# A change to a kernel

A Trainium2 kernel in raw Bass. Each change is traced through the code before it is run; then its result is given, and at the end why.

## The inputs

From the reference program:

~~~python
kernel_name = 'mk_xattn_ffn_d1_seqx_r8_e52e14'
~~~

The reference program's inputs, by name, type and shape:

~~~text
x: float32 [32, 56, 128]
ctx_1024: float32 [32, 1500, 128]
L0_xattn_Wq: float32 [128, 128]
L0_xattn_Wk: float32 [128, 128]
L0_xattn_Wv: float32 [128, 128]
L0_xattn_gru_wih: float32 [384, 128]
L0_xattn_gru_whh: float32 [384, 128]
L0_xattn_gru_bih: float32 [384]
L0_xattn_gru_bhh: float32 [384]
L0_xattn_slot_norm_w: float32 [128]
L0_xattn_input_norm_w: float32 [128]
L0_ffn_router_w: float32 [8, 128]
L0_ffn_w1: float32 [8, 512, 128]
L0_ffn_w2: float32 [8, 128, 512]
~~~

## The kernel

This version passes the check below. Parts that the changes do not touch are left out, as marked.

~~~python
from contextlib import ExitStack
import numpy as np
import concourse.bass as bass
from concourse import mybir
from concourse.alu_op_type import AluOpType as ALU
ACT = mybir.ActivationFunctionType
F32, F16 = mybir.dt.float32, mybir.dt.float16
AX_X = mybir.AxisListType.X
BATCH, SLOTS, D = 32, 56, 128
TOKENS = 1500
TP = 125
TPE = TP + 1
CHUNKS = TOKENS // TP
HALF = CHUNKS // 2
HI, LO = 0, 1
ITERS = 3
PAIR = 8
NPAIR = BATCH // PAIR
GROUP = 2
NG = PAIR // GROUP
GW = GROUP * SLOTS
PW = PAIR * SLOTS
ROWS = 2 * SLOTS
RT = PW // ROWS
STEPS = ITERS * PAIR
GSTEPS = ITERS * NG
RAW = 3
BANK = 512
TILE_TURNS = 2 * BANK // D
# ... lines 30 to 38 left out
CTX_UP, QK_UP, ATTN_UP, W_UP = 64.0, 64.0, 2.0 ** 15, 64.0
# ... lines 40 to 42 left out
def slot_attention_moe(nc, x, ctx, wq, wk, wv, wih, whh, bih, bhh, slot_w, input_w, router, w1, w2, out):
    with ExitStack() as stack:
        def sb(name, shape, dt=F32):
            return stack.enter_context(nc.sbuf_tensor(name, shape, dt))
        def psum(name, shape):
            return stack.enter_context(nc.psum_tensor(name, shape, F32))
        def sem(name):
            return stack.enter_context(nc.semaphore(name))
        ctx_raw = sb("ctx_raw", [128, RAW, CHUNKS, D])
        ctx_rows = sb("ctx_rows", [128, PAIR, 2, CHUNKS, D], F16)
# ... lines 53 to 55 left out
        ctx_rstd = sb("ctx_rstd", [128, 2, CHUNKS])
        soft = sb("soft", [128, 4, CHUNKS, SLOTS])
        attn = sb("attn", [128, 3, 2, CHUNKS, SLOTS], F16)
        top = sb("top", [128, 2, CHUNKS])
        rden = sb("rden", [128, 2, CHUNKS])
        h = sb("h", [128, NG, GW])
        q_rows = sb("q_rows", [GW, D])
        qk = sb("qk", [128, NG, 2, GW], F16)
        h_sq = sb("h_sq", [128, GW])
        h_ms = sb("h_ms", [GW, 1])
# ... lines 66 to 73 stand in the diff
        npre = sb("npre", [128, GW])
        x_in = sb("x_in", [ROWS, RT, D])
        acc = sb("acc", [ROWS, RT, D])
        normed = sb("normed", [ROWS, RT, D])
        stats = sb("stats", [ROWS, RT, 6])
        mv = sb("mv", [ROWS, RT, 2])
        row_var = sb("row_var", [ROWS, RT])
        row_rstd = sb("row_rstd", [ROWS, RT])
        ycols = sb("ycols", [128, PW])
        ycols16 = sb("ycols16", [128, 2, PW], F16)
# ... lines 84 to 95 left out
        wx_t = sb("wx_t", [128, 3 * D])
        wh_t = sb("wh_t", [128, 3 * D])
        wqk = sb("wqk", [128, D])
        vec_raw = sb("vec_raw", [8, D])
        vec = sb("vec", [128, 8])
        key_scale = sb("key_scale", [128, 1])
        value_scale = sb("value_scale", [128, 1])
        half_rz = sb("half_rz", [128, 2])
        ident = sb("ident", [128, 128])
        ones = sb("ones", [128, 128])
        ident16 = sb("ident16", [128, 128], F16)
        ones16 = sb("ones16", [128, 128], F16)
        half_col = sb("half_col", [128, 1])
        h_eps = sb("h_eps", [GW, 1])
        half_bhn = sb("half_bhn", [128, 1])
# ... lines 111 to 123 left out
        score_ps = psum("score_ps", [128, 4, 512])
        upd_ps = psum("upd_ps", [128, 2, 512])
        gru_ps = psum("gru_ps", [128, 2, 512])
# ... lines 127 to 131 left out
        ctx_loaded = [sem(f"ctx_loaded{r}") for r in range(RAW)]
        x_loaded, out_stored = sem("x_loaded"), sem("out_stored")
        setup_mm, setup_copied = sem("setup_mm"), sem("setup_copied")
        wtile_turned, wtile_copied = sem("wtile_turned"), sem("wtile_copied")
        squared, ssq_ready, ctx_scaled = sem("squared"), sem("ssq_ready"), sem("ctx_scaled")
        rows_hi_ready, rows_ready, ctx_turned = sem("rows_hi_ready"), sem("rows_ready"), sem("ctx_turned")
        cols_turned = [sem(f"cols_turned{b}") for b in range(PAIR)]
        cols_by_dve, cols_by_act = sem("cols_by_dve"), sem("cols_by_act")
        scores_ready, max_ready, shift_ready = sem("scores_ready"), sem("max_ready"), sem("shift_ready")
        exp_ready, den_ready, rden_ready = sem("exp_ready"), sem("den_ready"), sem("rden_ready")
        den_scaled, inv_ready, r_ghn_ready = sem("den_scaled"), sem("inv_ready"), sem("r_ghn_ready")
        soft_ready, attn_hi_ready, attn_ready = sem("soft_ready"), sem("attn_hi_ready"), sem("attn_ready")
        upd_ready, upd_normed = sem("upd_ready"), sem("upd_normed")
        gates_mm, gates_tanh, npre_ready = sem("gates_mm"), sem("gates_tanh"), sem("npre_ready")
        cand_ready, h_ready = sem("cand_ready"), sem("h_ready")
        h_squared = sem("h_squared")
        h_ms_ready, h_rstd_ready = sem("h_ms_ready"), sem("h_rstd_ready")
        q_turned = sem("q_turned")
# ... lines 150 to 155 stand in the diff
        y_hi_ready, y_split = sem("y_hi_ready"), sem("y_split")
        wtile_hi = sem("wtile_hi")
        normed_ready, normed_turned, cols_ready = sem("normed_ready"), sem("normed_turned"), sem("cols_ready")
        logits_ready, router_shift, router_exp = sem("logits_ready"), sem("router_shift"), sem("router_exp")
# ... lines 160 to 167 stand in the diff
        def tile_done_at(n):
            t, rest = divmod(n - LAG - GROUP - 1, GROUP)
            t -= GSTEPS - NG
            return t if 0 <= t < RT and rest == 0 else None
        def nth(i, per, n):
            return i * per + n
        def wait(eng, semaphore, value):
            eng.wait_ge(semaphore, value)
        def wait_reuse(eng, semaphore, i, per, n):
            if n >= 1:
                eng.wait_ge(semaphore, nth(i, per, n))
        class Chain:
# ... lines 180 to 182 left out
                self.base, self.count = base, 0
            def link(self, ins):
                self.count += 1
# ... lines 186 to 191 stand in the diff
        QUERIES_AT, TURN_Q_AT = 5 * HC + 1, 6 * HC + 3
        def early_at(n):
            b, rest = divmod(n - STEPS, GROUP)
            return b if 0 <= b < EARLY and rest == 0 else None
        ROUNDS = STEPS + LAG + 1
        def gates_at(n):
            gs, rest = divmod(n - LAG - 1, GROUP)
            return gs if 0 <= gs < GSTEPS and rest == 0 else None
        def slots_at(n):
            return gates_at(n - 1)
        def queries_at(n):
            m, rest = divmod(n + 2, GROUP)
            return m if rest == 0 and NG <= m < GSTEPS else None
        def up_home(n):
            return (score_ps if n % 4 < 2 else upd_ps)[:, n % 2, 0:PW]
        def cand_home(gs):
            return upd_ps[:, gs % 2, 2 * GW:3 * GW]
        def z_cand_home(gs):
            return upd_ps[:, gs % 2, 3 * GW:4 * GW]
# ... lines 211 to 289 left out
        def _(pe):
            def turn_ctx(j, b, t):
# ... lines 292 to 298 left out
                bank = upd_ps[:, n % 2, :].bitcast(F16)
                for k in range(TILE_TURNS):
                    part, c = divmod(TILE_TURNS * t + k, CHUNKS)
                    mm = pe.transpose(bank[:, k * D:(k + 1) * D], ctx_rows[:, b, part, c, :], ident16[:, :])
                mm.then_inc(ctx_turned, 1)
            def turn_normed(n):
                wait(pe, normed_ready, n)
                for t in range(RT):
                    mm = pe.transpose(gru_ps[:, 1, t * ROWS:(t + 1) * ROWS], normed[:, t, :],
                                      ident[0:ROWS, 0:ROWS])
                mm.then_inc(normed_turned, RT)
            def turn_slots(i, t):
                wait(pe, h_ready, nth(i, GSTEPS, GSTEPS - NG + t + 1))
                wait_reuse(pe, x1_ready, i, RT, t)
                pe.transpose(gru_ps[0:ROWS, 1, t * D:(t + 1) * D], h[:, t, :], ident[:, :]).then_inc(h_turned, 1)
            def turn_ffn_input(i, t):
# ... lines 315 to 322 stand in the diff
                wait_reuse(pe, qk_ready, i, GSTEPS, m)
                pe.matmul(gru_ps[0:GW, 1, SSQ_COL], h_sq[:, :], ones[:, 0:1], start=True, stop=True)
                pe.matmul(gru_ps[0:GW, 1, Q_COLS], h[:, g, :], wqk[:, :], start=True, stop=True).then_inc(q_mm, 1)
            def first_queries(i):
                wait(pe, h_squared, nth(i, GSTEPS, NG))
                for m in range(NG):
                    pe.matmul(gru_ps[0:GW, 0, m:m + 1], ycols[:, m * GW:(m + 1) * GW], ones[:, 0:1], start=True, stop=True)
                for m in range(NG):
                    mm = pe.matmul(gru_ps[0:GW, 1, m * D:(m + 1) * D], h[:, m, :], wqk[:, :], start=True, stop=True)
                mm.then_inc(q_mm, NG)
            def turn_first_q(i):
                wait(pe, q_ready, nth(i, GSTEPS, NG))
                for m in range(NG):
                    mm = pe.transpose(gru_ps[:, 0, m * GW:(m + 1) * GW], normed[:, m, :], ident[0:GW, 0:GW])
                mm.then_inc(q_turned, NG)
            def turn_q(i, m):
                wait(pe, q_ready, nth(i, GSTEPS, m + 1))
                pe.transpose(gru_ps[:, 1, QT_COLS], q_rows[:, :], ident[0:GW, 0:GW]).then_inc(q_turned, 1)
            def scores(i, s):
                b, g = s % PAIR, (s // GROUP) % NG
                if s % GROUP == 0:
                    wait(pe, qk_ready, nth(i, GSTEPS, s // GROUP + 1))
                if s < PAIR:
                    if i == 0:
                        wait(pe, cols_by_dve, b + 1)
                        wait(pe, cols_by_act, 2 * (b + 1))
                    else:
                        wait(pe, cols_turned[b], nth(i - 1, DMA, DMA))
                if s >= 3:
                    wait(pe, rden_ready, nth(i, STEPS, s - 2))
                else:
                    wait_reuse(pe, shift_ready, i, STEPS, s - 1)
                for c in range(CHUNKS):
                    o = (c % HALF) * SLOTS
                    for n, (cp, qp) in enumerate(PRODUCTS):
                        mm = pe.matmul(score_ps[:, 2 * (s % 2) + c // HALF, o:o + SLOTS], ctx_cols[:, b, cp, c, :],
# ... lines 359 to 394 stand in the diff
                e, c = divmod(n, HC)
                wait_reuse(pe, hid_ready, i, CH, n - 3)
                for k, (wp, yp) in enumerate(PRODUCTS):
                    mm = pe.matmul(up_home(n), w1_t[:, wp, e, c * D:(c + 1) * D], ycols16[:, yp, :],
                                   start=(k == 0), stop=(k == 2))
                mm.then_inc(up_ready, 1)
            def down(i, n):
# ... lines 402 to 405 left out
                for t in range(RT):
                    for k, (hp, wp) in enumerate(PRODUCTS):
                        mm = pe.matmul(score_ps[:, 2 + e % 2, t * D:(t + 1) * D],
# ... lines 409 to 431 left out
            for k in range(1, PREP):
                if 0 <= k - 2 < PAIR:
                    turn_ctx(0, k - 2, 2)
                for t in (2 * k - 2, 2 * k - 1):
                    if t < 2 * WTILES:
# ... lines 437 to 439 left out
                        for c in range(HC):
                            mm = pe.transpose(score_ps[:, t % 4, c * D:(c + 1) * D], stage[:, t % 2, c, :], ident[:, :])
                        mm.then_inc(wtile_turned, 1)
# ... lines 443 to 446 left out
                    first_queries(0)
                if k == 6:
                    turn_first_q(0)
# ... lines 450 to 484 stand in the diff
                    if n >= DOWN_LAG:
                        down(i, n - DOWN_LAG)
                    if more and n == 4 * HC + 2:
                        turn_normed(nth(i + 1, LNT_PER, RT))
                    if more and n == QUERIES_AT:
                        first_queries(i + 1)
                    if more and n == TURN_Q_AT:
# ... lines 492 to 499 left out
        def _(act):
            def square_ctx(j, b):
                wait(act, ctx_loaded[b % RAW], nth(j, 2 * DMA * raw_uses(b), 2 * DMA * (b // RAW + 1)))
                nc.scalar.activation(squares(b), ctx_raw[0:TP, b % RAW], ACT.Square, scale=1.0 / CTX_UP)\
                    .then_inc(squared, 1)
# ... lines 505 to 510 left out
            def copy_cols(dst, bank, n):
                wait(act, normed_turned, n)
                nc.scalar.copy(dst, bank[:, 0:PW]).then_inc(cols_ready, 1)
# ... lines 514 to 550 left out
            for k in range(1, PREP):
# ... lines 552 to 557 left out
                for t in (2 * k - 2, 2 * k - 1):
                    if t < 2 * WTILES:
                        act.wait_ge(wtile_turned, t + 1)
                        w = w1_t if t < WTILES else w2_t
                        nc.scalar.mul(w[:, HI, t % WTILES, :], score_ps[:, t % 4, :], W_UP).then_inc(wtile_hi, 1)
                if k - 1 < PAIR:
                    copy_turned(0, k - 1, 1)
                if k == 2:
                    wait(act, cols_ready, nth(0, LN_PER, 1))
                    first_square_h(0)
                if k == 3:
                    first_sum_of_squares(0)
                if k == 5:
# ... lines 571 to 617 stand in the diff
                def hid_hi(n):
                    wait(act, gelu_ready, nth(i, CH, n + 1))
                    wait_reuse(act, down_ready, i, CH, n - HRING + 1)
                    nc.scalar.copy(hidden[:, n % HRING, HI, 0:PW], up_home(n)).then_inc(hid_hi_ready, 1)
                for n in range(CH):
                    wait(act, up_ready, nth(i, CH, n + 1))
                    nc.scalar.activation(up_home(n), up_home(n), ACT.Gelu, scale=1.0 / W_UP).then_inc(gelu_ready, 1)
# ... lines 625 to 627 left out
                    if more:
# ... lines 629 to 634 left out
                        if n == QUERIES_AT - 1:
                            wait(act, cols_ready, nth(i + 1, LN_PER, 1))
# ... lines 637 to 643 left out
                if more:
# ... lines 645 to 648 left out
        @block.gpsimd
        def _(pool):
            chain = Chain(pool, pool_order)
# ... lines 652 to 665 stand in the diff
                nc.gpsimd.tensor_tensor(row_rstd[:, :], row_var[:, :], mhalf[0:ROWS, 0:RT], ALU.pow)\
                    .then_inc(rstd_ready, RT)
            def rstd_tile(i, t):
                wait(pool, var_ready, nth(i, LNT_PER, ln_tile(t)))
                chain.link(nc.gpsimd.tensor_tensor(row_var[:, t:t + 1], mv[:, t, 1:2], var_eps[:, 0:1], ALU.add))
                nc.gpsimd.tensor_tensor(row_rstd[:, t:t + 1], row_var[:, t:t + 1], mhalf[0:ROWS, 0:1], ALU.pow)\
                    .then_inc(rstd_ready, 1)
            def rstd_h(i, m):
                wait(pool, h_ms_ready, nth(i, GSTEPS, m + 1))
                nc.gpsimd.tensor_tensor(h_rstd[:, :], h_ms[:, :], mhalf[0:GW, 0:1], ALU.pow).then_inc(h_rstd_ready, 1)
            def first_rstd_h(i):
                wait(pool, h_ms_ready, nth(i, GSTEPS, NG))
# ... lines 678 to 689 left out
            chain.link(nc.gpsimd.tensor_copy(ident16[:, :], ident[:, :]))
            nc.gpsimd.tensor_copy(ones16[:, :], ones[:, :]).then_inc(consts_ready, 1)
            nc.gpsimd.memset(hidden[:, :, :, :].rearrange("p r h w -> p (r h w)"), 0.0).then_inc(zeros_ready, 1)
            rstd_rows(RT)
            for b in range(PAIR):
# ... lines 695 to 726 stand in the diff
                        if e == EXPERTS - 2:
                            first_rstd_h(i + 1)
                        if e == 2:
                            rstd_rows(nth(i + 1, LNT_PER, RT))
# ... lines 731 to 733 left out
        def _(dve):
# ... lines 735 to 738 left out
            def sum_squares(j, b):
                wait(dve, squared, nth(j, PAIR, b + 1))
                wait_reuse(dve, ctx_scaled, j, PAIR, b - 1)
                nc.vector.tensor_reduce(ssq[0:TP, b % 2], squares(b), AX_X, ALU.add).then_inc(ssq_ready, 1)
# ... lines 743 to 763 left out
            def add_slots(i, t):
                wait(dve, h_turned, nth(i, RT, t + 1))
                if t == 0:
                    wait(dve, out_stored, nth(i, DMA, DMA))
                nc.vector.tensor_tensor(acc[:, t, :], gru_ps[0:ROWS, 1, t * D:(t + 1) * D], x_in[:, t, :], ALU.add)\
                    .then_inc(x1_ready, 1)
                wait(dve, x1_ready, nth(i, RT, t + 1))
                chain.link(nc.vector.bn_stats(stats[:, t, :], acc[:, t, :]))
                nc.vector.memset(spare[:, :], 0.0)
                nc.vector.bn_aggr(mv[:, t, :], stats[:, t, :]).then_inc(var_ready, 1)
            def norm_tile(i, t):
                wait(dve, rstd_ready, nth(i, LNT_PER, ln_tile(t)))
                nc.vector.tensor_scalar(normed[:, t, :], acc[:, t, :], mv[:, t, 0:1], row_rstd[:, t:t + 1],
                                        ALU.subtract, ALU.mult).then_inc(normed_ready, 1)
# ... lines 778 to 835 left out
            def router_probs(i):
# ... lines 837 to 839 left out
                nc.vector.tensor_tensor(rs_z[:], logits, wide(rs_m[:]), ALU.subtract).then_inc(router_shift, 1)
# ... lines 841 to 844 left out
            def largest(src, dst):
# ... lines 846 to 848 left out
                chain.link(nc.vector.tensor_reduce(rs_m[:], rs_k[:], AX_X, ALU.max))
                chain.link(nc.vector.tensor_tensor(dst[:], rs_k[:], wide(rs_m[:]), ALU.is_equal))
            def second_largest():
                chain.link(nc.vector.scalar_tensor_tensor(out=rs_q[:], in0=rs_1[:], scalar=-2.0, in1=rs_p[:],
                                                          op0=ALU.mult, op1=ALU.add))
                largest(rs_q, rs_z)
            def mix_weights():
# ... lines 856 to 929 stand in the diff
                    if 1 <= n <= CH:
                        k = n - 1
                        wait(dve, hid_hi_ready, nth(i, CH, k + 1))
                        nc.vector.tensor_tensor(hidden[:, k % HRING, LO, 0:PW], up_home(k),
                                                hidden[:, k % HRING, HI, 0:PW], ALU.subtract).then_inc(hid_ready, 1)
# ... lines 935 to 983 left out
~~~

## The check

Each version is built for the chip and then run in the instruction-level simulator with its race detector on. The run must end, and the outputs must be finite and agree with the reference within bounds. A version can fail by a data race, a semaphore race, a deadlock, NaN or inf, wrong values, a read of memory that it has not written, or a refusal by the build. The simulator fills memory that was never written with NaN and refuses most reads of bytes that still belong to an earlier tile. The race detector takes semaphore waits and drains, with what follows from them, as order. Queue order serves between TensorE's matmuls and transposes, except in the row-tile case below; on another engine it does not order a compute instruction's write after an earlier compute instruction's read, whatever the distance. It also counts as data races, when nothing orders them, two engines on one PSUM bank and 32-partition quadrant, reads included; two matmuls from different row tiles of one tiling mode into one bank and quadrant; and two Pool instructions in which different Q7 cores both read or both write the same 16 partitions, the cores being counted from each operand's start partition. A wait on an engine's compute instruction covers its earlier compute instructions. Most reads of SBUF or PSUM bytes last written under another tensor's name are refused, padding included.

## Change 1, to the kernel above

~~~diff
--- before.py
+++ after.py
@@ -66,8 +66,8 @@
         h_rstd = sb("h_rstd", [GW, 1])
         first_ms = sb("first_ms", [GW, NG])
         first_rstd = sb("first_rstd", [GW, NG])
-        z_gate = sb("z_gate", [128, GW])
-        zh = sb("zh", [128, GW])
+        z_gate = sb("z_gate", [128, 2, GW])
+        zh = sb("zh", [128, 2, GW])
         inv_sum = sb("inv_sum", [128, GW])
         upd = sb("upd", [128, GW])
         gates = sb("gates", [128, 2 * GW])
@@ -150,6 +150,7 @@
         q_mm, q_ready = sem("q_mm"), sem("q_ready")
         qk_hi_ready, qk_ready = sem("qk_hi_ready"), sem("qk_ready")
         ghn_mm, ghn_ready, z_ready = sem("ghn_mm"), sem("ghn_ready"), sem("z_ready")
+        last_ghn_mm, last_ghn_ready = sem("last_ghn_mm"), sem("last_ghn_ready")
         zh_ready, cand_scaled = sem("zh_ready"), sem("cand_scaled")
         h_turned, x1_ready, var_ready, rstd_ready = sem("h_turned"), sem("x1_ready"), sem("var_ready"), sem("rstd_ready")
         zeros_ready, pads_filled = sem("zeros_ready"), sem("pads_filled")
@@ -160,8 +161,8 @@
         up_ready, gelu_ready, hid_hi_ready = sem("up_ready"), sem("gelu_ready"), sem("hid_hi_ready")
         hid_ready, down_ready, mixed = sem("hid_ready"), sem("down_ready"), sem("mixed")
         dve_order, pool_order = sem("dve_order"), sem("pool_order")
-        LN_PER = 2
-        LNT_PER = LN_PER * RT
+        LN_PER = 3
+        LNT_PER = 2 * RT
         assert NG == RT and GW == ROWS
         def ln_tile(t):
             return RT + t + 1
@@ -186,6 +187,10 @@
                 ins.then_inc(self.semaphore, 1)
                 self.eng.wait_ge(self.semaphore, self.base + self.count)
         PRODUCTS = ((HI, HI), (HI, LO), (LO, HI))
+        LAST = GSTEPS - 1
+        FIRST_TILES = (RT - 1) * ROWS
+        def gate_bank(gs):
+            return score_ps[:, 0] if gs == LAST else gru_ps[:, 0]
         LAG = 3
         PREP = PAIR + 2
         EARLY = 2
@@ -315,8 +320,8 @@
                 if t == 0:
                     wait(pe, shift_ready, nth(i, STEPS, STEPS))
                 wait(pe, normed_ready, nth(i, LNT_PER, ln_tile(t)))
-                pe.transpose(score_ps[:, 3, t * ROWS:(t + 1) * ROWS], normed[:, t, :], ident[0:ROWS, 0:ROWS])\
-                    .then_inc(normed_turned, 1)
+                home = score_ps[:, 2, 0:ROWS] if t == RT - 1 else score_ps[:, 3, t * ROWS:(t + 1) * ROWS]
+                pe.transpose(home, normed[:, t, :], ident[0:ROWS, 0:ROWS]).then_inc(normed_turned, 1)
             def queries(i, m):
                 g = m % NG
                 wait(pe, h_squared, nth(i, GSTEPS, m + 1))
@@ -359,36 +364,51 @@
                                        qk[:, g, qp, (b % GROUP) * SLOTS:(b % GROUP + 1) * SLOTS],
                                        start=(n == 0), stop=(n == 2))
                 mm.then_inc(scores_ready, 1)
-            def update(i, s):
+            def update_hi(i, s):
                 b, gs = s % PAIR, s // GROUP
-                wait(pe, attn_ready, nth(i, STEPS, s + 1))
+                wait(pe, attn_hi_ready, nth(i, STEPS, s + 1))
                 if s % GROUP == 0:
                     wait_reuse(pe, h_ready, i, GSTEPS, gs - 1)
                 o = (b % GROUP) * SLOTS
                 for c in range(CHUNKS):
-                    for n, (cp, ap) in enumerate(PRODUCTS):
+                    for cp in (HI, LO):
                         pe.matmul(upd_ps[:, gs % 2, o:o + SLOTS], ctx_rows[0:TPE, b, cp, c, :],
-                                  attn[0:TPE, s % 3, ap, c, :], start=(c == 0 and n == 0),
-                                  stop=(c == CHUNKS - 1 and n == 2))
+                                  attn[0:TPE, s % 3, HI, c, :], start=(s % GROUP == 0 and c == 0 and cp == HI),
+                                  stop=False, skip_group_check=True)
                 for c in range(CHUNKS):
-                    for ap in (HI, LO):
-                        mm = pe.matmul(upd_ps[:, gs % 2, GW + o:GW + o + SLOTS], ones16[0:TPE, :],
-                                       attn[0:TPE, s % 3, ap, c, :], start=(c == 0 and ap == HI),
-                                       stop=(c == CHUNKS - 1 and ap == LO))
+                    pe.matmul(upd_ps[:, gs % 2, GW + o:GW + o + SLOTS], ones16[0:TPE, :], attn[0:TPE, s % 3, HI, c, :],
+                              start=False, stop=False, skip_group_check=True)
+            def update_lo(i, s):
+                b, gs = s % PAIR, s // GROUP
+                wait(pe, attn_ready, nth(i, STEPS, s + 1))
+                o = (b % GROUP) * SLOTS
+                for c in range(CHUNKS):
+                    pe.matmul(upd_ps[:, gs % 2, o:o + SLOTS], ctx_rows[0:TPE, b, HI, c, :],
+                              attn[0:TPE, s % 3, LO, c, :], start=False, stop=(c == CHUNKS - 1), skip_group_check=True)
+                for c in range(CHUNKS):
+                    mm = pe.matmul(upd_ps[:, gs % 2, GW + o:GW + o + SLOTS], ones16[0:TPE, :],
+                                   attn[0:TPE, s % 3, LO, c, :], start=False, stop=(c == CHUNKS - 1),
+                                   skip_group_check=True)
                 mm.then_inc(upd_ready, 1)
             GATE_COLS = [slice(k * GW, (k + 1) * GW) for k in range(4)]
             def gates_of_slots(i, gs):
-                wait_reuse(pe, npre_ready, i, GSTEPS, gs)
+                if gs == LAST:
+                    wait(pe, shift_ready, nth(i, STEPS, STEPS - 1))
+                else:
+                    wait_reuse(pe, npre_ready, i, GSTEPS, gs)
                 for part in range(3):
                     cols = GATE_COLS[part if part < 2 else 3]
-                    mm = pe.matmul(gru_ps[:, 0, cols], wh_t[:, part * D:(part + 1) * D], h[:, gs % NG, :],
+                    mm = pe.matmul(gate_bank(gs)[:, cols], wh_t[:, part * D:(part + 1) * D], h[:, gs % NG, :],
                                    start=(part == 0), stop=(part == 2), skip_group_check=True)
-                mm.then_inc(ghn_mm, 1)
+                mm.then_inc(last_ghn_mm if gs == LAST else ghn_mm, 1)
             def gates_of_updates(i, gs):
                 wait(pe, upd_normed, nth(i, GSTEPS, gs + 1))
-                wait(pe, ghn_ready, nth(i, GSTEPS, gs + 1))
+                if gs == LAST:
+                    wait(pe, last_ghn_ready, nth(i, 1, 1))
+                else:
+                    wait(pe, ghn_ready, nth(i, LAST, gs + 1))
                 for part in range(3):
-                    mm = pe.matmul(gru_ps[:, 0, GATE_COLS[part]], wx_t[:, part * D:(part + 1) * D], upd[:, :],
+                    mm = pe.matmul(gate_bank(gs)[:, GATE_COLS[part]], wx_t[:, part * D:(part + 1) * D], upd[:, :],
                                    start=False, stop=True, skip_group_check=True)
                 mm.then_inc(gates_mm, 1)
             def up(i, n):
@@ -450,35 +470,52 @@
             pe.wait_ge(wtile_copied, 2 * WTILES)
             scores(0, 0)
             def body(i, more):
-                for n in range(ROUNDS):
+                for n in range(STEPS - 1):
                     gs, m = gates_at(n), queries_at(n)
                     if gs is not None:
                         gates_of_slots(i, gs)
                     if m is not None:
                         queries(i, m)
-                    if LAG <= n < STEPS + LAG:
-                        update(i, n - LAG)
-                    if n + 1 < STEPS:
-                        scores(i, n + 1)
+                    if n >= LAG:
+                        update_hi(i, n - LAG)
+                        update_lo(i, n - LAG)
+                    scores(i, n + 1)
                     if m is not None:
                         turn_q(i, m)
-                    if tile_done_at(n) is not None and tile_done_at(n) < RT - 1:
+                    if tile_done_at(n) is not None:
                         turn_slots(i, tile_done_at(n))
                     if gs is not None:
                         gates_of_updates(i, gs)
-                    if n >= STEPS and tile_done_at(n) is not None:
-                        turn_ffn_input(i, tile_done_at(n) - 1)
-                turn_slots(i, RT - 1)
-                turn_ffn_input(i, RT - 2)
-                turn_ffn_input(i, RT - 1)
-                wait(pe, cols_ready, nth(i, LN_PER, 2))
+                update_hi(i, STEPS - 4)
+                update_lo(i, STEPS - 4)
+                gates_of_slots(i, LAST)
+                gates_of_slots(i, LAST - 1)
+                update_hi(i, STEPS - 3)
+                update_lo(i, STEPS - 3)
+                update_hi(i, STEPS - 2)
+                update_hi(i, STEPS - 1)
+                update_lo(i, STEPS - 2)
+                turn_slots(i, 1)
+                update_lo(i, STEPS - 1)
+                gates_of_updates(i, LAST - 1)
+                gates_of_updates(i, LAST)
+                turn_ffn_input(i, 0)
+                turn_slots(i, 2)
+                turn_ffn_input(i, 1)
+                turn_slots(i, 3)
+                turn_ffn_input(i, 2)
+                turn_ffn_input(i, 3)
                 for t in range(RT):
+                    if t == 0:
+                        wait(pe, cols_ready, nth(i, LN_PER, 2))
+                    if t == RT - 1:
+                        wait(pe, cols_ready, nth(i, LN_PER, 3))
                     mm = pe.matmul(gru_ps[0:ROWS, 0, t * EXPERTS:(t + 1) * EXPERTS],
                                    ycols[:, t * ROWS:(t + 1) * ROWS], router_t[:, :], start=True, stop=True)
                 mm.then_inc(logits_ready, 1)
                 if i == 0:
                     pe.wait_ge(wtile_copied, 2 * WTILES)
-                wait(pe, y_split, nth(i, 1, 1))
+                wait(pe, y_split, nth(i, 2, 2))
                 for n in range(CH + DOWN_LAG):
                     if n < CH:
                         up(i, n)
@@ -571,47 +608,81 @@
                     scale_first_q(0)
                 if k == 6:
                     first_qk_hi(0)
+            def gate_tanh(i, gs):
+                wait(act, gates_mm, nth(i, GSTEPS, gs + 1))
+                wait_reuse(act, z_ready, i, GSTEPS, gs)
+                for part in range(2):
+                    nc.scalar.activation(gates[:, part * GW:(part + 1) * GW],
+                                         gate_bank(gs)[:, part * GW:(part + 1) * GW], ACT.Tanh,
+                                         bias=half_rz[:, part:part + 1], scale=0.5).then_inc(gates_tanh, 1)
+            def gate_of_state(i, gs):
+                wait(act, gates_tanh, nth(i, 2 * GSTEPS, 2 * gs + 2))
+                wait_reuse(act, h_ready, i, GSTEPS, gs - 1)
+                nc.scalar.activation(z_gate[:, gs % 2, :], gates[:, GW:2 * GW], ACT.Identity, bias=half_col[:, :],
+                                     scale=0.5).then_inc(z_ready, 1)
+            def candidate(i, gs):
+                wait(act, npre_ready, nth(i, GSTEPS, gs + 1))
+                nc.scalar.activation(cand_home(gs), npre[:, :], ACT.Tanh, bias=vec[:, 2:3]).then_inc(cand_ready, 1)
+            def attn_hi(i, s):
+                wait(act, soft_ready, nth(i, STEPS, s + 1))
+                wait_reuse(act, upd_ready, i, STEPS, s - 2)
+                nc.scalar.copy(attn[0:TP, s % 3, HI], soft[0:TP, s % 4]).then_inc(attn_hi_ready, 1)
+            def halve_ghn(i, gs):
+                if gs == LAST:
+                    wait(act, last_ghn_mm, nth(i, 1, 1))
+                else:
+                    wait(act, ghn_mm, nth(i, LAST, gs + 1))
+                nc.scalar.activation(gate_bank(gs)[:, 3 * GW:4 * GW], gate_bank(gs)[:, 3 * GW:4 * GW], ACT.Identity,
+                                     bias=half_bhn[:, :], scale=0.5)\
+                    .then_inc(last_ghn_ready if gs == LAST else ghn_ready, 1)
+            def exponentials(i, n):
+                wait(act, shift_ready, nth(i, STEPS, n + 1))
+                nc.scalar.activation(soft[0:TP, n % 4], soft[0:TP, n % 4], ACT.Exp, scale=1.0 / QK_UP)\
+                    .then_inc(exp_ready, 1)
             def body(i, more):
-                for n in range(ROUNDS):
+                for n in range(STEPS - 1):
                     gs, done, m = gates_at(n), slots_at(n), queries_at(n)
                     if m is not None:
                         square_h(i, m)
                         sum_of_squares(i, m)
                     if done is not None:
-                        wait(act, gates_mm, nth(i, GSTEPS, done + 1))
-                        for part in range(2):
-                            nc.scalar.activation(gates[:, part * GW:(part + 1) * GW],
-                                                 gru_ps[:, 0, part * GW:(part + 1) * GW], ACT.Tanh,
-                                                 bias=half_rz[:, part:part + 1], scale=0.5).then_inc(gates_tanh, 1)
-                        wait(act, gates_tanh, nth(i, 2 * GSTEPS, 2 * done + 2))
-                        wait_reuse(act, h_ready, i, GSTEPS, done)
-                        nc.scalar.activation(z_gate[:, :], gates[:, GW:2 * GW], ACT.Identity, bias=half_col[:, :],
-                                             scale=0.5).then_inc(z_ready, 1)
-                    if 2 <= n < STEPS + 2:
-                        s = n - 2
-                        wait(act, soft_ready, nth(i, STEPS, s + 1))
-                        wait_reuse(act, upd_ready, i, STEPS, s - 2)
-                        nc.scalar.copy(attn[0:TP, s % 3, HI], soft[0:TP, s % 4]).then_inc(attn_hi_ready, 1)
+                        gate_tanh(i, done)
+                        gate_of_state(i, done)
+                    if n >= 2:
+                        attn_hi(i, n - 2)
                     if m is not None:
                         scale_q(i, m)
                     if gs is not None:
-                        wait(act, ghn_mm, nth(i, GSTEPS, gs + 1))
-                        nc.scalar.activation(gru_ps[:, 0, 3 * GW:4 * GW], gru_ps[:, 0, 3 * GW:4 * GW], ACT.Identity,
-                                             bias=half_bhn[:, :], scale=0.5).then_inc(ghn_ready, 1)
+                        halve_ghn(i, gs)
                     if done is not None:
-                        wait(act, npre_ready, nth(i, GSTEPS, done + 1))
-                        nc.scalar.activation(cand_home(done), npre[:, :], ACT.Tanh, bias=vec[:, 2:3])\
-                            .then_inc(cand_ready, 1)
-                    if n < STEPS:
-                        wait(act, shift_ready, nth(i, STEPS, n + 1))
-                        nc.scalar.activation(soft[0:TP, n % 4], soft[0:TP, n % 4], ACT.Exp, scale=1.0 / QK_UP)\
-                            .then_inc(exp_ready, 1)
-                    if more and early_at(n + 1) is not None:
-                        square_ctx(i + 1, early_at(n + 1))
+                        candidate(i, done)
+                    exponentials(i, n)
                     if m is not None:
                         qk_hi(i, m)
-                copy_cols(ycols[:, :], score_ps[:, 3], nth(i, LNT_PER, ln_tile(RT - 1)))
-                nc.scalar.copy(ycols16[:, HI, :], score_ps[:, 3, 0:PW]).then_inc(y_hi_ready, 1)
+                gate_tanh(i, LAST - 2)
+                gate_of_state(i, LAST - 2)
+                attn_hi(i, STEPS - 3)
+                exponentials(i, STEPS - 1)
+                halve_ghn(i, LAST)
+                candidate(i, LAST - 2)
+                halve_ghn(i, LAST - 1)
+                if more:
+                    square_ctx(i + 1, 0)
+                attn_hi(i, STEPS - 2)
+                attn_hi(i, STEPS - 1)
+                if more:
+                    square_ctx(i + 1, 1)
+                gate_tanh(i, LAST - 1)
+                gate_of_state(i, LAST - 1)
+                candidate(i, LAST - 1)
+                gate_tanh(i, LAST)
+                gate_of_state(i, LAST)
+                candidate(i, LAST)
+                for n, (cols, bank) in enumerate(((slice(0, FIRST_TILES), score_ps[:, 3, 0:FIRST_TILES]),
+                                                  (slice(FIRST_TILES, PW), score_ps[:, 2, 0:ROWS]))):
+                    wait(act, normed_turned, nth(i, LNT_PER, ln_tile(RT - 2 + n)))
+                    nc.scalar.copy(ycols[:, cols], bank).then_inc(cols_ready, 1)
+                    nc.scalar.copy(ycols16[:, HI, cols], bank).then_inc(y_hi_ready, 1)
                 wait(act, router_shift, nth(i, 1, 1))
                 nc.scalar.activation(rs_e[:], rs_z[:], ACT.Exp).then_inc(router_exp, 1)
                 act.preload_act_table(ACT.Gelu)
@@ -652,14 +723,18 @@
             CTX_LINKS, LN_LINKS = 2, 1
             PRO = 4 + CTX_LINKS * PAIR + LN_LINKS
             PER = CTX_LINKS * PAIR + LN_LINKS + LN_LINKS * RT
-            def scale_ctx(j, b):
+            def root_ctx(j, b):
                 r = b % 2
                 wait(pool, ssq_ready, nth(j, PAIR, b + 1))
                 chain.link(nc.gpsimd.tensor_tensor(ctx_ms[0:TP, r], ssq[0:TP, r], ssq_eps[0:TP, :], ALU.add))
                 chain.link(nc.gpsimd.tensor_tensor(ctx_rstd[0:TP, r], ctx_ms[0:TP, r], mhalf[0:TP, :], ALU.pow))
+            def multiply_ctx(b):
                 rows = ctx_raw[0:TP, b % RAW]
-                nc.gpsimd.tensor_tensor(rows, rows, ctx_rstd[0:TP, r].unsqueeze(2).to_broadcast([TP, CHUNKS, D]),
+                nc.gpsimd.tensor_tensor(rows, rows, ctx_rstd[0:TP, b % 2].unsqueeze(2).to_broadcast([TP, CHUNKS, D]),
                                         ALU.mult).then_inc(ctx_scaled, 1)
+            def scale_ctx(j, b):
+                root_ctx(j, b)
+                multiply_ctx(b)
             def rstd_rows(n):
                 wait(pool, var_ready, n)
                 chain.link(nc.gpsimd.tensor_tensor(row_var[:, :], mv[:, :, 1], var_eps[:, :], ALU.add))
@@ -695,32 +770,42 @@
                 scale_ctx(0, b)
                 if b == 4:
                     first_rstd_h(0)
+            def keep_slots(i, gs):
+                wait(pool, z_ready, nth(i, GSTEPS, gs + 1))
+                nc.gpsimd.tensor_tensor(zh[:, gs % 2, :], z_gate[:, gs % 2, :], h[:, gs % NG, :], ALU.mult)\
+                    .then_inc(zh_ready, 1)
+            def attn_lo(i, s):
+                wait(pool, attn_hi_ready, nth(i, STEPS, s + 1))
+                nc.gpsimd.tensor_tensor(attn[0:TP, s % 3, LO], soft[0:TP, s % 4], attn[0:TP, s % 3, HI],
+                                        ALU.subtract).then_inc(attn_ready, 1)
             def body(i, more):
                 chain.enter(PRO + i * PER)
-                for n in range(ROUNDS):
-                    done = slots_at(n)
+                for n in range(STEPS - 1):
                     if queries_at(n) is not None:
                         rstd_h(i, queries_at(n))
-                    if done is not None:
-                        wait(pool, z_ready, nth(i, GSTEPS, done + 1))
-                        nc.gpsimd.tensor_tensor(zh[:, :], z_gate[:, :], h[:, done % NG, :], ALU.mult)\
-                            .then_inc(zh_ready, 1)
-                    if 2 <= n < STEPS + 2:
-                        s = n - 2
-                        wait(pool, attn_hi_ready, nth(i, STEPS, s + 1))
-                        nc.gpsimd.tensor_tensor(attn[0:TP, s % 3, LO], soft[0:TP, s % 4], attn[0:TP, s % 3, HI],
-                                                ALU.subtract).then_inc(attn_ready, 1)
-                    if 1 <= n <= STEPS:
+                    if slots_at(n) is not None:
+                        keep_slots(i, slots_at(n))
+                    if n >= 2:
+                        attn_lo(i, n - 2)
+                    if n >= 1:
                         s = n - 1
                         wait(pool, rden_ready, nth(i, STEPS, s + 1))
                         a = soft[0:TP, s % 4]
                         nc.gpsimd.tensor_tensor(a, a, rden[0:TP, s % 2].unsqueeze(2).to_broadcast([TP, CHUNKS, SLOTS]),
                                                 ALU.mult).then_inc(soft_ready, 1)
-                    if done is not None and tile_done_at(n - 1) is not None:
-                        rstd_tile(i, tile_done_at(n - 1))
-                    if more and n == STEPS + 1:
-                        scale_ctx(i + 1, 0)
-                rstd_tile(i, RT - 1)
+                keep_slots(i, LAST - 2)
+                attn_lo(i, STEPS - 3)
+                attn_lo(i, STEPS - 2)
+                attn_lo(i, STEPS - 1)
+                rstd_tile(i, 0)
+                if more:
+                    root_ctx(i + 1, 0)
+                keep_slots(i, LAST - 1)
+                keep_slots(i, LAST)
+                for t in range(1, RT):
+                    rstd_tile(i, t)
+                if more:
+                    multiply_ctx(0)
                 if more:
                     for e in range(1, EXPERTS):
                         scale_ctx(i + 1, e)
@@ -856,74 +941,126 @@
                 chain.link(nc.vector.tensor_tensor(mix[:], rs_1[:], rs_z[:], ALU.add))
                 chain.link(nc.vector.scalar_tensor_tensor(out=mix[:], in0=mix[:], scalar=1.0 / W_UP, in1=rs_p[:],
                                                           op0=ALU.mult, op1=ALU.mult))
+            def banks(n):
+                return score_ps[0:TP, 2 * (n % 2):2 * (n % 2) + 2, 0:HALF * SLOTS].rearrange("p h (c k) -> p h c k", k=SLOTS)
+            def den_home(s, k):
+                o = HALF * SLOTS + k * CHUNKS
+                return score_ps[0:TP, 2 * ((s + 1) % 2) + 1, o:o + CHUNKS]
+            def maxima(i, n):
+                wait(dve, scores_ready, nth(i, STEPS, n + 1))
+                nc.vector.tensor_reduce(top[0:TP, n % 2], banks(n), AX_X, ALU.max).then_inc(max_ready, 1)
+            def subtract_maxima(i, n):
+                wait(dve, max_ready, nth(i, STEPS, n + 1))
+                wait_reuse(dve, attn_ready, i, STEPS, n - 3)
+                tops = top[0:TP, n % 2].rearrange("p (h c) -> p h c", h=2).unsqueeze(3).to_broadcast([TP, 2, HALF, SLOTS])
+                nc.vector.tensor_tensor(soft[0:TP, n % 4].rearrange("p (h c) k -> p h c k", h=2), banks(n), tops,
+                                        ALU.subtract).then_inc(shift_ready, 1)
+            def slot_sums(i, s):
+                wait(dve, exp_ready, nth(i, STEPS, s + 1))
+                nc.vector.tensor_reduce(den_home(s, 0), soft[0:TP, s % 4], AX_X, ALU.add).then_inc(den_ready, 1)
+            def lower_sums(i, s):
+                wait(dve, den_ready, nth(i, STEPS, s + 1))
+                nc.vector.tensor_scalar(den_home(s, 1), den_home(s, 0), 1.0 / ATTN_UP, None, ALU.mult)\
+                    .then_inc(den_scaled, 1)
+            def invert_sums(i, s):
+                wait(dve, den_scaled, nth(i, STEPS, s + 1))
+                wait_reuse(dve, soft_ready, i, STEPS, s - 1)
+                nc.vector.reciprocal(rden[0:TP, s % 2], den_home(s, 1)).then_inc(rden_ready, 1)
+            def divide_by_sums(i, s):
+                wait(dve, rden_ready, nth(i, STEPS, s + 1))
+                a = soft[0:TP, s % 4]
+                nc.vector.tensor_tensor(a, a, rden[0:TP, s % 2].unsqueeze(2).to_broadcast([TP, CHUNKS, SLOTS]),
+                                        ALU.mult).then_inc(soft_ready, 1)
+            def before_candidate(i, gs):
+                if gs == LAST:
+                    wait(dve, last_ghn_ready, nth(i, 1, 1))
+                    wait(dve, cand_ready, nth(i, GSTEPS, gs))
+                else:
+                    wait(dve, ghn_ready, nth(i, LAST, gs + 1))
+                wait(dve, gates_tanh, nth(i, 2 * GSTEPS, 2 * gs + 2))
+                nc.vector.scalar_tensor_tensor(out=npre[:, :], in0=gates[:, 0:GW], scalar=1.0,
+                                               in1=gate_bank(gs)[:, 3 * GW:4 * GW],
+                                               op0=ALU.add, op1=ALU.mult).then_inc(r_ghn_ready, 1)
+                wait(dve, r_ghn_ready, nth(i, GSTEPS, gs + 1))
+                nc.vector.tensor_tensor(npre[:, :], gate_bank(gs)[:, 2 * GW:3 * GW], npre[:, :], ALU.add)\
+                    .then_inc(npre_ready, 1)
+            def scale_candidate(i, gs):
+                wait(dve, cand_ready, nth(i, GSTEPS, gs + 1))
+                nc.vector.scalar_tensor_tensor(out=z_cand_home(gs), in0=z_gate[:, gs % 2, :], scalar=1.0,
+                                               in1=cand_home(gs), op0=ALU.subtract, op1=ALU.mult)\
+                    .then_inc(cand_scaled, 1)
+            def new_slots(i, gs):
+                wait(dve, cand_scaled, nth(i, GSTEPS, gs + 1))
+                wait(dve, zh_ready, nth(i, GSTEPS, gs + 1))
+                nc.vector.tensor_tensor(h[:, gs % NG, :], zh[:, gs % 2, :], z_cand_home(gs), ALU.subtract)\
+                    .then_inc(h_ready, 1)
+            def divide_update(i, gs):
+                wait(dve, upd_ready, nth(i, STEPS, GROUP * (gs + 1)))
+                nc.vector.reciprocal(inv_sum[:, :], upd_ps[:, gs % 2, GW:2 * GW]).then_inc(inv_ready, 1)
+                wait(dve, inv_ready, nth(i, GSTEPS, gs + 1))
+                if gs == LAST:
+                    wait(dve, gates_mm, nth(i, GSTEPS, gs))
+                nc.vector.tensor_tensor(upd[:, :], upd_ps[:, gs % 2, 0:GW], inv_sum[:, :], ALU.mult)\
+                    .then_inc(upd_normed, 1)
             def body(i, more):
                 chain.enter(PRO + i * PER)
-                for n in range(ROUNDS):
-                    gs, done, m, s = gates_at(n), slots_at(n), queries_at(n), n - 1
-                    if n < STEPS:
-                        banks = score_ps[0:TP, 2 * (n % 2):2 * (n % 2) + 2, 0:HALF * SLOTS]\
-                            .rearrange("p h (c k) -> p h c k", k=SLOTS)
-                        wait(dve, scores_ready, nth(i, STEPS, n + 1))
-                        nc.vector.tensor_reduce(top[0:TP, n % 2], banks, AX_X, ALU.max).then_inc(max_ready, 1)
+                for n in range(STEPS - 1):
+                    gs, done, s = gates_at(n), slots_at(n), n - 1
+                    maxima(i, n)
                     if queries_at(n - 1) is not None:
                         qk_lo(i, queries_at(n - 1))
-                    den_ps, dup_ps = [score_ps[0:TP, 2 * (n % 2) + 1, HALF * SLOTS + k * CHUNKS:HALF * SLOTS + (k + 1) * CHUNKS]
-                                      for k in range(2)]
-                    if 0 <= s < STEPS:
-                        wait(dve, exp_ready, nth(i, STEPS, s + 1))
-                        nc.vector.tensor_reduce(den_ps, soft[0:TP, s % 4], AX_X, ALU.add).then_inc(den_ready, 1)
-                    if done is not None and tile_done_at(n - 1) is not None:
-                        add_slots(i, tile_done_at(n - 1))
+                    if s >= 0:
+                        slot_sums(i, s)
                     if done is not None:
-                        wait(dve, ghn_ready, nth(i, GSTEPS, done + 1))
-                        wait(dve, gates_tanh, nth(i, 2 * GSTEPS, 2 * done + 2))
-                        nc.vector.scalar_tensor_tensor(out=npre[:, :], in0=gates[:, 0:GW], scalar=1.0,
-                                                       in1=gru_ps[:, 0, 3 * GW:4 * GW],
-                                                       op0=ALU.add, op1=ALU.mult).then_inc(r_ghn_ready, 1)
-                        wait(dve, r_ghn_ready, nth(i, GSTEPS, done + 1))
-                        nc.vector.tensor_tensor(npre[:, :], gru_ps[:, 0, 2 * GW:3 * GW], npre[:, :], ALU.add)\
-                            .then_inc(npre_ready, 1)
-                    if n < STEPS:
-                        wait(dve, max_ready, nth(i, STEPS, n + 1))
-                        wait_reuse(dve, attn_ready, i, STEPS, n - 3)
-                        tops = top[0:TP, n % 2].rearrange("p (h c) -> p h c", h=2).unsqueeze(3)\
-                            .to_broadcast([TP, 2, HALF, SLOTS])
-                        nc.vector.tensor_tensor(soft[0:TP, n % 4].rearrange("p (h c) k -> p h c k", h=2), banks,
-                                                tops, ALU.subtract).then_inc(shift_ready, 1)
-                    if 0 <= s < STEPS:
-                        wait(dve, den_ready, nth(i, STEPS, s + 1))
-                        nc.vector.tensor_scalar(dup_ps, den_ps, 1.0 / ATTN_UP, None, ALU.mult).then_inc(den_scaled, 1)
+                        before_candidate(i, done)
+                    subtract_maxima(i, n)
+                    if s >= 0:
+                        lower_sums(i, s)
                     if done is not None:
-                        wait(dve, cand_ready, nth(i, GSTEPS, done + 1))
-                        nc.vector.scalar_tensor_tensor(out=z_cand_home(done), in0=z_gate[:, :], scalar=1.0,
-                                                       in1=cand_home(done),
-                                                       op0=ALU.subtract, op1=ALU.mult).then_inc(cand_scaled, 1)
-                    if done is not None:
-                        wait(dve, cand_scaled, nth(i, GSTEPS, done + 1))
-                        wait(dve, zh_ready, nth(i, GSTEPS, done + 1))
-                        nc.vector.tensor_tensor(h[:, done % NG, :], zh[:, :], z_cand_home(done), ALU.subtract).then_inc(h_ready, 1)
-                    if 0 <= s < STEPS:
-                        wait(dve, den_scaled, nth(i, STEPS, s + 1))
-                        wait_reuse(dve, soft_ready, i, STEPS, s - 1)
-                        nc.vector.reciprocal(rden[0:TP, s % 2], dup_ps).then_inc(rden_ready, 1)
+                        scale_candidate(i, done)
+                        new_slots(i, done)
+                    if s >= 0:
+                        invert_sums(i, s)
                     if gs is not None:
-                        wait(dve, upd_ready, nth(i, STEPS, GROUP * (gs + 1)))
-                        nc.vector.reciprocal(inv_sum[:, :], upd_ps[:, gs % 2, GW:2 * GW]).then_inc(inv_ready, 1)
-                    if gs is not None:
-                        wait(dve, inv_ready, nth(i, GSTEPS, gs + 1))
-                        nc.vector.tensor_tensor(upd[:, :], upd_ps[:, gs % 2, 0:GW], inv_sum[:, :], ALU.mult)\
-                            .then_inc(upd_normed, 1)
-                    if n >= STEPS and tile_done_at(n) is not None:
-                        norm_tile(i, tile_done_at(n) - 1)
-                    if more and early_at(n) is not None:
-                        sum_squares(i + 1, early_at(n))
-                add_slots(i, RT - 1)
-                norm_tile(i, RT - 2)
-                norm_tile(i, RT - 1)
-                wait(dve, y_hi_ready, nth(i, 1, 1))
-                wait(dve, cols_ready, nth(i, LN_PER, 2))
-                nc.vector.tensor_tensor(ycols16[:, LO, :], ycols[:, :], ycols16[:, HI, :], ALU.subtract)\
-                    .then_inc(y_split, 1)
+                        divide_update(i, gs)
+                maxima(i, STEPS - 1)
+                slot_sums(i, STEPS - 2)
+                subtract_maxima(i, STEPS - 1)
+                lower_sums(i, STEPS - 2)
+                invert_sums(i, STEPS - 2)
+                before_candidate(i, LAST - 2)
+                slot_sums(i, STEPS - 1)
+                divide_by_sums(i, STEPS - 2)
+                lower_sums(i, STEPS - 1)
+                invert_sums(i, STEPS - 1)
+                divide_by_sums(i, STEPS - 1)
+                scale_candidate(i, LAST - 2)
+                new_slots(i, LAST - 2)
+                divide_update(i, LAST - 1)
+                add_slots(i, 0)
+                if more:
+                    sum_squares(i + 1, 0)
+                divide_update(i, LAST)
+                before_candidate(i, LAST - 1)
+                add_slots(i, 1)
+                before_candidate(i, LAST)
+                scale_candidate(i, LAST - 1)
+                new_slots(i, LAST - 1)
+                norm_tile(i, 0)
+                scale_candidate(i, LAST)
+                new_slots(i, LAST)
+                add_slots(i, 2)
+                add_slots(i, 3)
+                for t in range(1, RT):
+                    norm_tile(i, t)
+                for n, (cols, bank) in enumerate(((slice(0, FIRST_TILES), score_ps[:, 3, 0:FIRST_TILES]),
+                                                  (slice(FIRST_TILES, PW), score_ps[:, 2, 0:ROWS]))):
+                    wait(dve, y_hi_ready, nth(i, 2, n + 1))
+                    wait(dve, cols_ready, nth(i, LN_PER, n + 2))
+                    nc.vector.tensor_tensor(ycols16[:, LO, cols], bank, ycols16[:, HI, cols], ALU.subtract)\
+                        .then_inc(y_split, 1)
+                if more:
+                    sum_squares(i + 1, 1)
                 router_probs(i)
                 for n in range(CH + HC):
                     e, c = divmod(n, HC)
~~~

### Trace

1. Hunks in order.
- z_gate and zh gain a second slot.
- last_ghn_mm and last_ghn_ready are new semaphores.
- LN_PER becomes 3; LNT_PER stays 2*RT = 8.
- LAST = 11, FIRST_TILES = 336, and gate_bank puts group 11 in score_ps bank 0.
- turn_ffn_input sends tile 3 to score_ps bank 2.
- update is split into update_hi and update_lo, with one start per bank and group.
- The PE body loops n = 0..22 and is then written out.
- ACT gets named helpers and a written tail, with the column copies in two parts.
- Pool splits scale_ctx into root_ctx and multiply_ctx, and its tail is written out.
- DVE gets helpers and a written tail; soft steps 22 and 23 are divided on DVE.

2. Constants: STEPS = 24, GROUP = 2, NG = RT = 4, GSTEPS = 12, GW = ROWS = 112. gates_at(4) = 0, gates_at(12) = 4 and gates_at(22) = 9. slots_at(5) = 0 and slots_at(21) = 8, so group 9's slot work starts the tail as LAST-2. tile_done_at(22) = (22-6)/2-8 = 0, so the loop turns slot tile 0, waiting for h_ready 9, which new_slots(8) gives at n = 21. The groups are all covered once.

3. Do the merged accumulation groups lose sums? For s = 20, `start=(s % GROUP == 0 and c == 0 and cp == HI)` clears the bits of upd_ps bank 0 over all 128 output partitions. Columns 0:56 and 112:168 then overwrite and accumulate; s = 21 finds the bits of 56:112 and 168:224 clear and overwrites them first. Steps 22 and 23 interleave in bank 1 on disjoint columns, with no second start. The PSUM page of the Trainium skill gives precisely this idiom as valid. cand_home's data survives, since only bits are cleared, and update_hi(22) waits for h_ready 10, after new_slots(9) read bank 1.

4. Can soft_ready be met by the wrong engine? Pool gives counts up to 22 (step 21) and DVE gives 23 and 24. invert_sums(22) waits only for 21. However slot_sums(23) precedes divide_by_sums(22) on DVE and waits for exp_ready 24, and ACT issues exponentials(23) after attn_hi(21), whose `wait(act, soft_ready, ...)` is 22. At that time only Pool can have supplied it, so the increments are ordered.

5. Gate buffers. gate_of_state(11) writes z_gate[1] after h_ready 10, so new_slots(9) is over, with both readers of that slot. keep_slots(11) writes zh[1] after z_ready 12, which inherits that order. gate_tanh(11) overwrites gates after z_ready 11; the r half was read before npre_ready 11, which candidate(10) awaited earlier on ACT. before_candidate(11) overwrites npre only after cand_ready 11. All of these are held by printed waits.

6. Bank 0 of score_ps for group 11: gates_of_slots waits for shift_ready 23, so step 22's scores have been read. Step 23 lives in banks 2 and 3, and its sums in bank 1 (den_home(23): 2*(24%2)+1 = 1). No engine shares bank 0 unordered there. ghn_mm and ghn_ready now count 11 a body, and nth(i, LAST, gs+1) matches for gs 0..10.

7. divide_update(11) writes upd only after gates_mm 11, after the matmuls of group 10. PE issues update_lo(23) before gates_of_updates(10), so both of its waits are satisfiable. Pool links: rstd_tile 4, root_ctx 2 and later ones still total PER = 21. The definition of squares is left out; square_ctx(1,0) in any case comes after ACT waited for upd_ready 20.

8. Now the tail as a wait graph. PE, after turn_slots(1) and update_lo(23): gates_of_updates(10), gates_of_updates(11), turn_ffn_input(0), turn_slots(2), turn_ffn_input(1), turn_slots(3), turn_ffn_input(2), turn_ffn_input(3).
DVE: new_slots(10), norm_tile(0), scale_candidate(11), new_slots(11), add_slots(2), add_slots(3), then norm_tile(1), (2), (3).

9. Run with i = 0. turn_ffn_input(0) waits for normed_ready ln_tile(0) = 4+0+1 = 5. Four come from the first normalisation (turn_normed uses RT as its count) and the fifth from norm_tile(0), which stands before add_slots(2); it needs rstd_ready 5, given by Pool's rstd_tile(0). That passes. turn_slots(2) waits for h_ready 8+2+1 = 11 and x1_ready 2; new_slots(10) and add_slots(1) supply them, and h_turned becomes 3. add_slots(2) can then run and gives x1_ready 3.

10. Next on PE is turn_ffn_input(1): `wait(pe, normed_ready, nth(i, LNT_PER, ln_tile(t)))` asks for 6. The sixth increment is norm_tile(1). Does DVE reach it? The code reads `add_slots(i, 2)`, `add_slots(i, 3)`, then `for t in range(1, RT): norm_tile(i, t)`. add_slots(3) begins with `wait(dve, h_turned, nth(i, RT, t + 1))`, that is h_turned 4. The fourth increment is turn_slots(3), and PE issues it after turn_ffn_input(1).

11. Could another increment break the loop? h_turned is raised only in turn_slots among the printed lines, once a tile, and normed_ready 6 cannot come from norm_tile(2) or (3), which stand later still on DVE. The first normalisation gives four a body, since LNT_PER = 8 = 4 + 4. Waits block the engine's in-order stream, so neither engine passes: PE holds at normed_ready 6 and DVE at h_turned 4. Pool's rstd_tile(1) can finish, but this frees neither. The old tail turned slot tile 3 before input tiles 2 and 3, and in its rounds norm_tile(t-1) followed add_slots(t-1) without needing tile t's turn in that way.

12. Remaining places. ACT waits for normed_turned of tile 2 and Pool ends its rows at var_ready of tile 3, so both stall behind the same pair. The column splits would fit: y_hi_ready and y_split count 2 and cols_ready counts 3 a body. DVE reads bank 3 or 2 after ACT's copies of that bank, through the waits on cols_ready and y_hi_ready.

13. Weighing: the waits followed on the accumulation, gate and soft hand-overs all close. The cycle PE turn_ffn_input(1) → DVE norm_tile(1) → DVE add_slots(3) → PE turn_slots(3) → PE turn_ffn_input(1) is met on every schedule in the first body. The forecast is a deadlock.

Verdict before the run: it deadlocks (chance of passing: 3 in 100).

### Result

The version deadlocked.

~~~text
DeadlockException: Deadlock detected!
simulate(): machine quiescent with 36 timeline(s) still parked — deadlock:
  core 0 I-127: parked on SemWait { wait: SyncWait { sync_type: semaphore, id: 169, ant_name: Some("x1_ready"), wait_mode: sem_ge_imm, wait_value: Some(4), wait_reg: None }, receive_overhead_ns: 0 }
  core 0 I-13640: parked on SemWait { wait: SyncWait { sync_type: semaphore, id: 178, ant_name: Some("normed_turned"), wait_mode: sem_ge_imm, wait_value: Some(7), wait_reg: None }, receive_overhead_ns: 8 }
  core 0 I-15615: parked on SemWait { wait: SyncWait { sync_type: semaphore, id: 170, ant_name: Some("var_ready"), wait_mode: sem_ge_imm, wait_value: Some(8), wait_reg: None }, receive_overhead_ns: 35 }
[cut]
~~~

## Trying a fix

Step 10 of the trace found this. ACT's park at normed_turned 7 and Pool's at var_ready 8 are tile 2's transpose and add_slots(3) missing; x1_ready 4 also needs add_slots(3), its waiter likely in left-out code. DVE must reach norm_tile(1) before add_slots(3), as PE's order demands. The rest is cut.

~~~diff
--- before.py
+++ after.py
@@ -1051,6 +1051,7 @@
                 new_slots(i, LAST)
                 add_slots(i, 2)
+                norm_tile(i, 1)
                 add_slots(i, 3)
-                for t in range(1, RT):
+                for t in range(2, RT):
                     norm_tile(i, t)
                 for n, (cols, bank) in enumerate(((slice(0, FIRST_TILES), score_ps[:, 3, 0:FIRST_TILES]),
~~~

norm_tile(1) needs only rstd_ready 6, which follows var_ready 6 from add_slots(1), so normed_ready 6 arrives, PE passes turn_ffn_input(1) and issues turn_slots(3), and add_slots(3) follows. Every count stays the same, and the two DVE calls touch different tile slices. The remaining risk is a race that the deadlock hid, above all in the earlier squares, whose memory is in a left-out line; the printed hand-overs close. Chance of passing: 82 in 100.

The patched version passed the check.

The run confirms that the patched version ends, with no race and with outputs within bounds; it was not run on a chip. The patch cures the fault: it breaks the wait cycle and adds no semaphore or wait. It gives up nothing of the change except that `add_slots(i, 3)` now stands behind the `rstd_ready` wait of `norm_tile(i, 1)`. The order of calls on PE is another place to mend. The tries' link from `x1_ready` 4 to left-out code stays likely.

## Why change 1 failed

The deciding rule is in the code: a wait blocks everything behind it in its engine's stream. Before the change, PE issued `turn_slots(i, RT - 1)` ahead of `turn_ffn_input(i, RT - 2)`, so `add_slots(i, RT - 1)` could safely stand ahead of `norm_tile(i, RT - 2)` on DVE. The Trainium skill's page on debugging hangs names unsatisfiable semaphore waits as a cause of kernel hangs, so a chip would hang too (not run).

The trace in hindsight. The forecast of the trace was right. Steps 8 to 10 decided it by listing both tails and following each wait to its increment. Step 11 ruled out other increments, and step 12 foresaw the stalls of ACT and Pool that the message shows.

Step 7 is false in "after ACT waited for upd_ready 20". The last such wait before `square_ctx(i + 1, 0)` is in `attn_hi(i, STEPS - 3)`, with s = 21, which asks for s - 2 = 19. The wait for 20 belongs to `attn_hi(i, STEPS - 2)`, issued afterwards. `halve_ghn(i, LAST)` does order ACT after `update_lo(20)`, that is `upd_ready` 21.

Step 7 also left open the unprinted body of `squares`. The pass of the patched version settles that doubt for the simulator.

To carry over. When a tail of rounds is unrolled by hand on two engines that feed each other tile by tile, write both call orders side by side and check that each wait's increment is issued on the other engine before that engine waits for anything that this one issues after the wait.
